# A change to a kernel

A Trainium2 kernel in raw Bass. Each change is traced through the code before it is run; then its result is given, and at the end why.

## The inputs

From the reference program:

~~~python
kernel_name = 'mk_prb_d1_jaxref_r8_d39e0a'
_drawn_inputs = setup_inputs
def setup_inputs(seed: int=0):
    np.random.seed(seed)
    _w = jnp.asarray
    def _L0_attn_setup():
        import jax, jax.numpy as jnp
        import numpy as np
        NUM_BUCKETS = 63
        def _rp_bucket(N):
            rel = jnp.arange(N)[None, :] - jnp.arange(N)[:, None]
            half = NUM_BUCKETS // 2
            return (jnp.clip(rel, -half, half) + half).astype(jnp.int32)
        key = jax.random.key(seed)
        ks = jax.random.split(key, 7)
        B, N, C, H = (4, 128, 128, 16)
        hd = C // H
        g = lambda k, shp, sc: jax.random.normal(k, shp, jnp.float32) * sc
        return {'x': g(ks[0], (B, N, C), 1.0), 'w_qkv': g(ks[1], (3 * C, C), C ** (-0.5)), 'w_proj': g(ks[2], (C, C), C ** (-0.5)), 'b_proj': jnp.zeros((C,), jnp.float32), 'rpe_q_table': g(ks[3], (H, hd, NUM_BUCKETS), 0.02), 'rpe_k_table': g(ks[4], (H, hd, NUM_BUCKETS), 0.02), 'rpe_v_table': g(ks[5], (H, NUM_BUCKETS, hd), 0.02)}
    _L0_attn_in = _L0_attn_setup()
    def _L0_ffn_setup():
        import jax, jax.numpy as jnp
        import numpy as np
        E = 64
        K = 6
        CAP = 64
        ROUTE_SCALE = 1.0
        key = jax.random.key(seed)
        ks = jax.random.split(key, 9)
        B, S, D, I = (2, 128, 128, 88)
        SI = 2 * I
        s = 0.02
        return {'x': jax.random.normal(ks[0], (B, S, D), jnp.float32), 'gate_w': jax.random.normal(ks[1], (E, D), jnp.float32) * s, 'gate_b': jnp.zeros((E,), jnp.float32), 'w1': jax.random.normal(ks[2], (E, I, D), jnp.float32) * s, 'w2': jax.random.normal(ks[3], (E, D, I), jnp.float32) * s, 'w3': jax.random.normal(ks[4], (E, I, D), jnp.float32) * s, 'ws1': jax.random.normal(ks[5], (SI, D), jnp.float32) * s, 'ws2': jax.random.normal(ks[6], (D, SI), jnp.float32) * s, 'ws3': jax.random.normal(ks[7], (SI, D), jnp.float32) * s}
    _L0_ffn_in = _L0_ffn_setup()
    _d = {'L0_attn_x': _L0_attn_in['x'], 'L0_attn_w_qkv': _L0_attn_in['w_qkv'], 'L0_attn_w_proj': _L0_attn_in['w_proj'], 'L0_attn_b_proj': _L0_attn_in['b_proj'], 'L0_attn_rpe_q_table': _L0_attn_in['rpe_q_table'], 'L0_attn_rpe_k_table': _L0_attn_in['rpe_k_table'], 'L0_attn_rpe_v_table': _L0_attn_in['rpe_v_table'], 'L0_ffn_gate_w': _L0_ffn_in['gate_w'], 'L0_ffn_gate_b': _L0_ffn_in['gate_b'], 'L0_ffn_w1': _L0_ffn_in['w1'], 'L0_ffn_w2': _L0_ffn_in['w2'], 'L0_ffn_w3': _L0_ffn_in['w3'], 'L0_ffn_ws1': _L0_ffn_in['ws1'], 'L0_ffn_ws2': _L0_ffn_in['ws2'], 'L0_ffn_ws3': _L0_ffn_in['ws3']}
    _x0 = _d['L0_attn_x']
    _d['L0_attn_x'] = jax.random.normal(jax.random.fold_in(jax.random.key(seed), 1), (4, 1024, 128), dtype=_x0.dtype)
    del _x0
    return _d
def setup_inputs(seed=0):
    import zlib
    import numpy as np
    out = dict(_drawn_inputs(seed))
    spreads = {'L0_attn_b_proj': (0.0, 0.367), 'L0_ffn_gate_b': (0.0, 0.8)}
    factors = {'L0_attn_rpe_q_table': 39.96,
     'L0_attn_rpe_k_table': 64.0,
     'L0_attn_rpe_v_table': 16.493,
     'L0_ffn_gate_w': 8.0,
     'L0_ffn_w1': 8.0,
     'L0_ffn_w2': 8.0,
     'L0_ffn_w3': 8.0,
     'L0_ffn_ws1': 8.0,
     'L0_ffn_ws2': 8.0,
     'L0_ffn_ws3': 8.0}
    for name, (base, spread) in spreads.items():
        noise = np.random.default_rng([zlib.crc32(name.encode()), seed]).standard_normal(out[name].shape)
        drawn = base * np.exp(spread * noise) if base else spread * noise
        out[name] = jnp.asarray(drawn.astype(out[name].dtype))
    for name, factor in factors.items():
        out[name] = (out[name] * factor).astype(out[name].dtype)
    return out
~~~

## The kernel

This version passes the check below. Parts that the changes do not touch are left out, as marked.

~~~python
from contextlib import ExitStack
import concourse.bass as bass
from concourse import mybir
F32 = mybir.dt.float32
BF16 = mybir.dt.bfloat16
I32 = mybir.dt.int32
ALU = mybir.AluOpType
ACT = mybir.ActivationFunctionType
AX = mybir.AxisListType
P = 128
COMBOS = 6
K_PART = [0, 0, 1, 1, 0, 2]
Q_PART = [0, 1, 0, 1, 2, 0]
TILE = 32
WIN = 3 * TILE
SPAN = 6 * TILE
# ... lines 17 to 33 stand in the diff
        eng.wait_ge(sem, value)
def span(lo, hi, half):
    lo, hi = max(lo, 512 * half), min(hi, 512 * half + 512)
# ... lines 37 to 46 left out
def program(nc, x, wqkvg, w_proj, b_proj, rk_far, rq_far, rk_dist, rq_dist, rv_rows, rv_far,
            gate_b, w13, w2, ws1, ws3, ws2, ident_c, tri_c, kconst_c, vmask_c, slot_c, out):
    B, N, C = x.shape
    T = B * N
    NB = T // P
    G = T // 512
    H = 16
    HD = C // H
    HEADS = B * H
    NJ = N // P
    E = gate_b.shape[1]
    I = w13.shape[3]
    QUADS = E // 4
    assert (T // 512) % 2 == 0 and QUADS % 2 == 0
    SC = float(HD) ** -0.5
    CAP = 64
    hm = 30
    LISTS = 25
    ctx = ExitStack()
    with ctx:
        def sb(name, shape, dt=F32):
            return ctx.enter_context(nc.sbuf_tensor(name, shape, dt))
        def sem(name):
# ... lines 70 to 83 stand in the diff
        X = sb("X", [P, NB, C])
        XNA = sb("XNA", [P, NB, C])
        VR = sb("VR", [P, B, NJ, H, HD])
        TV = sb("TV", [P, H, VARS, HD])
        PT = sb("PT", [P, TILE + NJ * N + TILE])
        tops = sb("tops", [P, 2, NJ, TILE])
        top = sb("top", [P, TILE])
        Q1 = sb("Q1", [ROWS, PAIR, N], BF16)
        K1 = sb("K1", [ROWS, PAIR, N], BF16)
        Q2 = sb("Q2", [ROWS, PAIR, N], BF16)
        K2 = sb("K2", [ROWS, PAIR, N], BF16)
        Qd = sb("Qd", [ROWS, N], BF16)
        Ka = sb("Ka", [ROWS, N], BF16)
        tabq = sb("tabq", [ROWS, P], BF16)
        tabk = sb("tabk", [ROWS, P], BF16)
        WT = sb("WT", [P, PAIR, 2 * N])
        Vst = sb("Vst", [P, 2, NJ, VARS, 9])
        dq_e = sb("dq_e", [P, N])
        dq_s = sb("dq_s", [P, N])
        ajp = sb("ajp", [P, 3, NJ, P], BF16)
# ... lines 104 to 130 left out
        def cut(t, at, shape, dt=F32):
# ... lines 132 to 141 left out
        at = 0
        QB = NB // 4
        RB, at = cut(ew2, 0, [P, QB, E])
        RV66, at = cut(ew, 0, [P, QB, E + 2])
# ... lines 146 to 151 left out
        QP = [QP0]
        KP = [cut(TOEf, 0, [P, 3, 512], BF16)[0]]
        CP = [cut(TOEf, 768, [P, 3, 512], BF16)[0]]
# ... lines 155 to 162 left out
        Z, fz = cut(PT, fz, [P, 1024])
# ... lines 164 to 168 left out
        WTb = WTf.bitcast(BF16).rearrange("p (r s j n) -> p r s j n", r=PAIR, s=4, j=NJ)
        at = 0
        HG, at = cut(WTf, at, [P, 2, 512])
        wq_s, at = cut(WTf, at, [P, 3 * C + E])
        ws1_s, at = cut(WTf, at, [P, 2 * I])
        ws3_s, at = cut(WTf, at, [P, 2 * I])
        ws2_s, at = cut(WTf, at, [P, 2, C])
        bp_s, at = cut(WTf, at, [P, C])
        cqk, at = cut(WTf, at, [P, 2, 2 * H])
        st6, at = cut(WTf, at, [P, NB, 6])
        mean, at = cut(WTf, at, [P, NB])
        rstd, at = cut(WTf, at, [P, NB])
        tmpn, at = cut(WTf, at, [P, 2, NB])
        assert at <= 3072
        ygf = yg[:, :]
        at = 0
        gb_s, at = cut(ygf, at, [P, E])
        trib, at = cut(ygf, at, [P, P], BF16)
        rmax, at = cut(ygf, at, [P, NB])
        rsum, at = cut(ygf, at, [P, NB])
        top8, at = cut(ygf, at, [P, NB, 8])
        pcol, at = cut(ygf, at, [P, 1])
# ... lines 191 to 212 left out
        EG = [dq_e[0:I, 256 * p:256 * p + 256] for p in range(2)]
        EY = [dq_s[:, 512 * p:512 * p + 256].rearrange("p (a n) -> p a n", n=P) for p in range(2)]
        Y = XNA
# ... lines 216 to 223 stand in the diff
        stats_ready, rstd_ready = sem("stats_ready"), sem("rstd_ready")
        xn_ready, c_half = sem("xn_ready"), sem("c_half")
        xt_psum, xt_ready, qk_psum, qf_ready, kf_ready = (
            sem("xt_psum"), sem("xt_ready"), sem("qk_psum"), sem("qf_ready"), sem("kf_ready"))
        vg_psum, vg_copied = sem("vg_psum"), sem("vg_copied")
        sh_psum, sh_silu, sh_ready, z_psum, z_added = (
            sem("sh_psum"), sem("sh_silu"), sem("sh_ready"), sem("z_psum"), sem("z_added"))
        c_psum, cf_ready, cqk_scaled = sem("c_psum"), sem("cf_ready"), sem("cqk_scaled")
        q_cut, k_cut, c_cut, stacks_out = sem("q_cut"), sem("k_cut"), sem("c_cut"), [sem("stacks_out0"), sem("stacks_out1")]
        tv_psum, tv_ready, tabs_cut, tabs_out = (
            sem("tv_psum"), sem("tv_ready"), sem("tabs_cut"), sem("tabs_out"))
        route_max, route_exp, scores_ready, key_ready, key_psum, key_read, lists_ready, lists_psum, tok_read, tok_ready, pt_free = (
            sem("route_max"), sem("route_exp"), sem("scores_ready"), sem("key_ready"), sem("key_psum"), sem("key_read"),
            sem("lists_ready"), sem("lists_psum"), sem("tok_read"), sem("tok_ready"), sem("pt_free"))
        exb_zeroed = sem("exb_zeroed")
        list_of, halves_ready, halves_in = sem("list_of"), sem("halves_ready"), sem("halves_in")
        rows_out, y_in, acc_added, acc_in = sem("rows_out"), [sem(f"y_in{n}") for n in range(4)], sem("acc_added"), sem("acc_in")
        rows1_in, rows2_in, qd_in, ka_in = sem("rows1_in"), sem("rows2_in"), sem("qd_in"), sem("ka_in")
        wt_in = [sem(f"wt_in{q}") for q in range(CHUNKS)]
        s1_ready, s1_read, s2_ready, s2_read = (
            sem("s1_ready"), sem("s1_read"), sem("s2_ready"), sem("s2_read"))
        top_ready, top_psum, top_read, mparts_ready, mrow_in = (
            sem("top_ready"), sem("top_psum"), sem("top_read"), sem("mparts_ready"), sem("mrow_in"))
        dq_psum, dq_copied, dq_out, dq_in = sem("dq_psum"), sem("dq_copied"), sem("dq_out"), sem("dq_in")
        aj_psum, aj_high, aj_copied, aj_mid, aj_parts, aj_out = (
            sem("aj_psum"), sem("aj_high"), sem("aj_copied"), sem("aj_mid"), sem("aj_parts"), sem("aj_out"))
        win_in, toe_in, toe_out = [sem("win_in0"), sem("win_in1")], sem("toe_in"), sem("toe_out")
        y_psum, ym_ready = sem("y_psum"), sem("ym_ready")
        v_ready, pv_done, o_copied, fin_psum, on_ready = (
            sem("v_ready"), sem("pv_done"), sem("o_copied"), sem("fin_psum"), sem("on_ready"))
        ex_T, ex_Tc, ex_h, ex_silu, ex_g, ex_y, ex_yc, ex_out = (
            sem("ex_T"), sem("ex_Tc"), sem("ex_h"),
            sem("ex_silu"), sem("ex_g"), sem("ex_y"), sem("ex_yc"), [sem("ex_out0"), sem("ex_out1")])
        w13_in = [sem(f"w13_in{k}") for k in range(SETS)]
        w2_in = [sem(f"w2_in{k}") for k in range(SETS)]
        xb_in = [sem(f"xb_in{k}") for k in range(SETS)]
        rel_done = sem("rel_done")
        y_added = sem("y_added")
        pj_T, pj_Tc, pj_y, pj_add, stored = (
            sem("pj_T"), sem("pj_Tc"), sem("pj_y"), sem("pj_add"), sem("stored"))
# ... lines 264 to 276 left out
        def after(g, count, n=1):
# ... lines 278 to 291 left out
                          ).then_inc(w2_in[k], 16)
        def place(h):
            pair, r = divmod(h, 2 * H)
# ... lines 295 to 305 stand in the diff
        @block.sync
        def _(sp):
            def parts_out(dst, src, part, sem_):
                for n in range(0, COMBOS, 2):
                    a, b = part[n], part[n + 1]
                    s = src[:, a:a + 1, :].ap
# ... lines 312 to 317 stand in the diff
                sp.dma_start(X[:, n * g:n * g + n, :], xv[:, n * g:n * g + n, :]).then_inc(x_in, 16)
            for dst, src in ((tres[:, 0, :], rk_dist), (tres[:, 1, :], rq_dist), (ident[:, :], ident_c)):
                sp.dma_start(dst, src).then_inc(tabs_in, 16)
            for dst, src in ((wq_s, wqkvg), (ws1_s, ws1), (ws3_s, ws3), (wp[:, :], w_proj),
                             (cqk[:, 0, :], rk_far), (cqk[:, 1, :], rq_far)):
                sp.dma_start(dst, src).then_inc(w_in, 16)
            sp.dma_start(ws2_s[0:I], ws2.rearrange("c i d -> i c d")).then_inc(w_in, 16)
            sp.dma_start(rvr_s, rv_rows.rearrange("m h d -> m (h d)")).then_inc(w_in, 16)
            sp.dma_start(rev_s, rows(ident_c, 3, [[1, P], [1, P]])).then_inc(w_in, 16)
# ... lines 327 to 331 left out
            parts_out(tab_stack[:, :, 0, :], tprt[:, :, 0, :], K_PART, tabs_out)
            parts_out(tab_stack[:, :, 1, :], tprt[:, :, 1, :], Q_PART, tabs_out)
            sp.wait_ge(zero_set, 1)
            sp.wait_ge(tv_ready, 1)
            edge = (REACH - DIST) // 2
            sp.dma_start(toe_d[:, 0:edge, :].rearrange("h m d -> h (m d)"), Z[0:H, 0:edge * HD]).then_inc(toe_out, 16)
            sp.dma_start(rows(toe_d, (edge + DIST) * HD, [[8 * HD, edge // 8], [REACH * HD, H], [1, 8 * HD]]),
# ... lines 339 to 356 stand in the diff
            for p in range(2):
# ... lines 358 to 397 stand in the diff
                if on(-1) and fresh(h - 1):
                    wait(sp, y_psum, h - 1)
# ... lines 400 to 412 stand in the diff
                    for n in range(3):
                        sp.dma_start(Q2[ROW_M + n:ROW_M + n + 1, h % PAIR, :].rearrange("p (c j) -> p c j", j=TILE),
                                     mparts[:, n, :]).then_inc(mrow_in, 16)
                if on(2):
# ... lines 417 to 430 stand in the diff
                    n = 2 * (C + E)
                    sp.wait_ge(exb_zeroed, 1)
                    sp.dma_start(acc_d.rearrange("(p a) c -> p (a c)", p=P)[:, n * h:n * h + n],
                                 exb[:, :, :].rearrange("p a c -> p (a c)")).then_inc(acc_zeroed, 16)
# ... lines 435 to 437 left out
                if 0 <= h + 2 < 28 and (h + 2) % 7 == 0:
                    q = (h + 2) // 7
# ... lines 440 to 452 stand in the diff
                    load_w2(sp, {13: 1, 16: 2}[h])
                if h == 22:
# ... lines 455 to 457 left out
                    load_w2(sp, 3)
                if h == 24:
# ... lines 460 to 470 stand in the diff
            load_w13(sp, SETS - 1)
            load_w2(sp, SETS - 1)
# ... lines 473 to 486 left out
            sp.wait_ge(dq_out, 16 * HEADS)
# ... lines 488 to 491 left out
            sp.wait_ge(stored, 16 * G)
        @block.gpsimd
# ... lines 494 to 503 stand in the diff
            pool.memset(tabk[:, :], 0.0)
            for J in range(2):
                pool.memset(Vst[:, J, :, :, :], 1.0)
            pool.memset(zcol[:, :], 0.0).then_inc(zcol_set, 1)
            pool.sem_inc(pads_set, 1)
            pool.wait_ge(zcol_set, 1)
            zero_row = zcol[:, :].broadcast_to([P, 512])
            pool.wait_ge(c_in, 16)
            def group(g, p, k2):
# ... lines 513 to 516 left out
                gstep(pool.tensor_tensor(KR, KF, KP[p][:, 0, :], ALU.subtract), 1)
                gstep(pool.tensor_tensor(KP[p][:, 1, :], KR, zero_row, ALU.add), 2)
                gstep(pool.tensor_tensor(KR, KR, KP[p][:, 1, :], ALU.subtract), 3)
                pool.tensor_tensor(KP[p][:, 2, :], KR, zero_row, ALU.add).then_inc(k_cut, 1)
                pool.wait_ge(c_half, g + 1)
                gstep(pool.tensor_tensor(CR[0:64, :], CR[0:64, :], CP[p][0:64, 1, :], ALU.subtract), 4)
                pool.tensor_tensor(CP[p][0:64, 2, :], CR[0:64, :], zero_row[0:64, :], ALU.add).then_inc(c_cut, 1)
# ... lines 524 to 534 left out
            def combine(n, half):
                pool.wait_ge(y_in[n // 8], 16)
                wait(pool, acc_added, 16 * (2 * n + half))
# ... lines 538 to 541 left out
            def window(h, part):
                pool.wait_ge(pv_done, NJ * h + 4 * part + 4)
                if part == 0:
                    wait(pool, y_psum, h)
                base = PT[:, 4 * part * (N + P):4 * part * (N + P) + SPAN]
                src = rows(base, base.offset, [list(base.ap[0]), [N + P, 4], [1, SPAN]])
                pool.tensor_copy(WP[:, 4 * part:4 * part + 4, :], src).then_inc(win_in[part], 1)
            def iteration(i, c, peeled):
# ... lines 550 to 552 left out
                if 0 <= h - 1 - hm < tiles:
                    combine(h - 1 - hm, 1)
# ... lines 555 to 561 stand in the diff
                        pool.wait_ge(aj_copied, 2 * h + 7 + part)
                        pool.tensor_copy(low[:, 0], r1).then_inc(aj_mid, 1)
                        pool.wait_ge(aj_mid, 2 * h + 7 + part)
                        pool.tensor_tensor(low[:, 1], r1, low[:, 0], ALU.subtract).then_inc(aj_parts, 1)
                if 0 <= h - (hm - SETS + 1) < SETS - 1:
                    pool.wait_ge(tok_ready, 1)
                    pool.wait_ge(rows_out, ROWS_OUT)
                    pool.wait_ge(acc_zeroed, ACC_ZEROS)
                    dispatch(h - (hm - SETS + 1))
                m = h - hm
# ... lines 572 to 585 left out
            pool.wait_ge(y_psum, hm - 1)
# ... lines 587 to 594 left out
        def _(pe):
            def mm(o, l, r, start=True, stop=True):
                return pe.matmul(o, l, r, start=start, stop=stop, skip_group_check=True)
            pe.sem_inc(fin_psum, 1)
# ... lines 599 to 671 left out
            dq_turn = pe.alloc_register("dq_turn")
            aj_turn = pe.alloc_register("aj_turn")
            key_turn = pe.alloc_register("key_turn")
            key_head = pe.alloc_register("key_head")
            def own(sem_, value, per):
                wait(pe, sem_, value - per * gone[0])
# ... lines 678 to 762 left out
            def dq_free(h):
                wait(pe, dq_copied, min(h, HEADS))
            def aj_free(h):
                wait(pe, aj_copied, 2 * min(h, HEADS))
            def top_free(h):
                own(top_read, min(h, HEADS), 1)
            def fin_free(h):
                own(on_ready, min(h, HEADS), 1)
            def iteration(h, looped):
                on = lambda n: looped or 0 <= h + n < HEADS
                q_r, j_r = (None, None) if looped else routing(h)
                for s in range(SLOTS):
                    if s == 0 and j_r == 3:
# ... lines 776 to 781 stand in the diff
                    if not looped and projected(h, s):
                        project(projected(h, s), HEADS // 2)
                    if on(1):
                        first_unit(h + 1, s)
                    if s == 1 and on(0):
# ... lines 787 to 799 stand in the diff
                    if s >= LAG and on(0):
# ... lines 801 to 824 stand in the diff
                                J = 4 * part + a
                                pe.matmul(PS[:, bank, a * P:a * P + DIST], dq_s[0:DIST, J * P:(J + 1) * P],
                                          ident[0:DIST, 0:DIST], start=a == 0, stop=False, is_transpose=True,
                                          skip_group_check=True)
                            for a in range(4):
                                J = 4 * part + a
                                ins = mm(PS[:, bank, a * P:a * P + DIST], Ka[:, J * P:(J + 1) * P], tabk[:, 0:DIST],
# ... lines 832 to 844 stand in the diff
                                pe.wait_ge(win_in[part], h)
                        own(toe_in, 16 * sum(fresh(k) for k in range(h)), 8)
# ... lines 847 to 852 stand in the diff
                            pe.reg_add(key_head, key_head, 7)
                            pe.reg_add(key_turn, key_turn, 1)
                            keys_by_expert(key_turn)
                    if s == 13 and looped:
                        pe.reg_add(heads_done, heads_done, 1)
                        pe.reg_add(dq_turn, dq_turn, 1)
                        pe.reg_add(aj_turn, aj_turn, 2)
                    if s == 15 and on(-1):
                        own(ym_ready, h, 1)
                        for q in range(4):
                            ins = mm(PS[TILE * q:TILE * q + HD, 4 + (h - 1) % 2, 0:256], ysel[:, q // 2, :],
# ... lines 864 to 869 left out
            def pairs(h, n, keys_done):
# ... lines 871 to 875 left out
                with nc.Fori(0, n, engines=[pe.engine], hint_back_edge=True, head_slot={pe.engine: 0}):
                    iteration(h, True)
                    iteration(h + 1, True)
                    pe.sem_inc(s1_read, -2 * SLOTS)
                    pe.sem_inc(s2_read, -2 * SLOTS)
                    pe.sem_inc(rows1_in, -2 * ROWS_IN)
                    pe.sem_inc(rows2_in, -2 * ROWS_IN)
                    for q in range(CHUNKS):
                        pe.sem_inc(wt_in[q], -2 * WINDOWS)
                    pe.sem_inc(mrow_in, -2 * 48)
                    pe.sem_inc(v_ready, -2)
                    pe.sem_inc(o_copied, -2)
                    pe.sem_inc(top_ready, -2)
                    pe.sem_inc(top_read, -2)
                    pe.sem_inc(on_ready, -2)
# ... lines 891 to 898 stand in the diff
            pairs(2, (LISTS - 1) // 2, 1)
            for h in range(LISTS + 1, hm):
                iteration(h, False)
            pe.wait_ge(dq_copied, hm + 4)
            own(s1_read, SLOTS * (hm + 1), SLOTS)
            own(s2_read, SLOTS * hm - LAG, SLOTS)
# ... lines 905 to 911 left out
            def hidden(e):
# ... lines 913 to 916 left out
                for m in range(4):
                    for w in range(2):
                        half, a = m // 2, m % 2
                        at = a * P + half * CAP
# ... lines 921 to 926 left out
            for e in range(QUADS):
# ... lines 928 to 935 left out
                for m in range(4):
                    half, a = m // 2, m % 2
# ... lines 938 to 946 left out
        def _(act):
# ... lines 948 to 953 left out
            def group(g, p, k2):
# ... lines 955 to 959 left out
                act.activation(QP[p][:, 0, :], PS[:, 1, :], ACT.Copy, scale=SC).then_inc(qf_ready, 1)
# ... lines 961 to 963 left out
                act.activation(KP[p][:, 0, :], PS[:, 2, :], ACT.Copy).then_inc(kf_ready, 1)
# ... lines 965 to 973 left out
                act.activation(CP[p][0:64, 0, :], PS[0:64, 1, :], ACT.Copy).then_inc(cf_ready, 1)
# ... lines 975 to 981 left out
            def keys_out(q):
                act.wait_ge(key_psum, q + 1)
                wait(act, list_of, q)
                act.activation(KT[:, CAP:CAP + 512], PS[:, 7, :], ACT.Copy).then_inc(key_read, 1)
# ... lines 986 to 989 left out
            def exps(i, c, u):
                h = 4 * i + c
                act.wait_ge(s2_ready, SLOTS * h + u + 1)
                J, half = u // 2, u % 2
                if isinstance(h, int) and h == 0 and u == 0:
                    act.wait_ge(pt_free, 1)
                if half == 0:
                    wait(act, pv_done, NJ * (h - 1) + J + 1)
                    wait(act, win_in[J // 4], h)
                act.activation(PT[:, TILE + N * J + 512 * half:TILE + N * J + 512 * half + 512],
                               PS[:, 2 + u % 2, :], ACT.Exp).then_inc(s2_read, 1)
            def project(groups):
                for g in groups:
                    act.wait_ge(pj_T, g + 1)
                    wait(act, pj_y, g - 1)
                    act.activation(CT[:, g % 2, :].rearrange("p (t q x) -> p q t x", q=4, x=TILE),
                                   PS[:, g % 2, :].rearrange("p (q t x) -> p q t x", q=4, x=TILE), ACT.Copy).then_inc(pj_Tc, 1)
            def iteration(i, c, peeled):
                h = 4 * i + c
                on = lambda n: (not peeled) or 0 <= c + n < HEADS
# ... lines 1010 to 1023 stand in the diff
                    if s == 12 and routing(h)[1] == 0:
                        route_exps(routing(h)[0])
# ... lines 1026 to 1029 left out
                    if s >= LAG and on(0):
                        exps(i, c, s - LAG)
                    if s < LAG and on(-1):
                        exps(i, c - 1, s + SLOTS - LAG)
                    if s == 4 and on(-2):
# ... lines 1035 to 1039 left out
            act.wait_ge(y_psum, hm - 1)
            act.wait_ge(dq_out, 16 * (hm + 4))
            def copy_columns(e, p):
                act.wait_ge(ex_T, e + 1)
                wait(act, ex_h, e - 1)
                act.activation(XBT[p], PS[:, p, 0:256], ACT.Copy).then_inc(ex_Tc, 1)
            def silu(e, p):
# ... lines 1047 to 1053 stand in the diff
            for e in range(QUADS):
                if e + 1 < QUADS:
                    silu(e + 1, (e + 1) % 2)
# ... lines 1057 to 1064 left out
        def _(dve):
            n = [0]
            def step(ins):
# ... lines 1068 to 1077 stand in the diff
            ins.then_inc(bn_done, 1)
            dve.wait_ge(bn_done, 1)
            step(dve.tensor_copy(tmpn[:, 0, :], st6[:, :, 1]))
# ... lines 1081 to 1088 left out
            dve.sem_inc(stats_ready, 1)
# ... lines 1090 to 1102 left out
            def far_half(g, p, gstep):
                dve.wait_ge(cf_ready, g + 1)
                gstep(dve.tensor_tensor(CR[0:64, :], CF[0:64, :], CP[p][0:64, 0, :], ALU.subtract))
                dve.tensor_copy(CP[p][0:64, 1, :], CR[0:64, :]).then_inc(c_half, 1)
            def group(g, p, k2):
# ... lines 1108 to 1121 left out
                dve.tensor_copy(QP[p][:, 2, :], QR).then_inc(q_cut, 1)
                dve.wait_ge(vg_psum, g + 1)
                for a in range(2):
                    src = PS[:, 3 + a, 0:384].rearrange("p (q n) -> p q n", q=2)
# ... lines 1126 to 1230 left out
            def tokens(part):
                key, tok, empty, dump = (tok_f[:, k, :] for k in range(4))
# ... lines 1233 to 1244 left out
                if part == 3:
                    for half in range(2):
                        at, other = slice(CAP * half, CAP * half + CAP), slice(CAP - CAP * half, P - CAP * half)
# ... lines 1248 to 1259 left out
            dve.sem_inc(psum_zeroed, 1)
            def iteration(i, c, peeled):
                h = 4 * i + c
                on = lambda m: (not peeled) or 0 <= c + m < HEADS
                for s in range(SLOTS):
# ... lines 1265 to 1275 left out
                    if s == 1 and on(0):
# ... lines 1277 to 1281 left out
                        dve.tensor_reduce(mx[:, 0, :], PS[0:TILE, 6, 0:P].rearrange("p (g j) -> p j g", g=4), AX.X, ALU.max,
# ... lines 1283 to 1289 left out
                    if s == 4 and on(0):
                        wait(dve, pv_done, NJ * (h - 1))
                        b, kind = place(h)
                        v = VR[:, b, :, kind, :]
# ... lines 1294 to 1300 stand in the diff
                        dve.reciprocal(rden[:, :, :], o[:, :, :, HD]).then_inc(rden_ready, 1)
                        dve.wait_ge(rden_ready, h - 1)
                        b, kind = place(hh)
# ... lines 1304 to 1311 stand in the diff
                        dve.tensor_tensor(dst, src, ajp[:, 0, 4 * part:4 * part + 4, 0:DIST],
                                          ALU.subtract).then_inc(aj_copied, 1)
                    if s == 13 and on(-1):
                        dve.wait_ge(y_psum, h)
                        wait(dve, rel_done, h - 1)
                        dve.tensor_tensor(Ym[:, :].rearrange("p (m x) -> p m x", x=8),
                                          PS[:, 6, :].rearrange("p (m x) -> p m x", x=8),
                                          ymask[:, :].unsqueeze(1).broadcast_to([P, 64, 8]),
# ... lines 1320 to 1327 left out
                if c == -1:
                    dve.wait_ge(zeros_out, ZEROS)
                    dve.wait_ge(toe_out, 48)
                    for p in range(2):
                        dve.wait_ge(stacks_out[p], STORES * (G // 2))
                    dve.memset(PT[:, 0:TILE], 0.0)
                    dve.memset(PT[:, TILE + NJ * N:], 0.0).then_inc(pt_free, 1)
            steps = iterations(dve, iteration)
            next(steps)
            dve.wait_ge(dq_out, 16 * (hm + 4))
# ... lines 1338 to 1341 left out
            def weighted(e):
# ... lines 1343 to 1345 left out
                for a in range(2):
                    for half in range(2):
                        at = slice(CAP * half, CAP * half + CAP)
# ... lines 1349 to 1355 stand in the diff
                    silu(e + 1, (e + 1) % 2, 0)
                weighted(e)
            for p in range(2):
# ... lines 1359 to 1362 left out
def kernel(**inputs):
# ... lines 1364 to 1367 left out
    H, HD, NBK = a["attn_rpe_q_table"].shape
    C = H * HD
    E, D = a["ffn_gate_w"].shape
    I = a["ffn_w1"].shape[1]
# ... lines 1372 to 1427 left out
~~~

## The check

Each version is built for the chip and then run in the instruction-level simulator with its race detector on. The run must end, and the outputs must be finite and agree with the reference within bounds. A version can fail by a data race, a semaphore race, a deadlock, NaN or inf, wrong values, a read of memory that it has not written, or a refusal by the build. The simulator fills memory that was never written with NaN and refuses most reads of bytes that still belong to an earlier tile.

## Change 1, to the kernel above

~~~diff
--- before.py
+++ after.py
@@ -17,17 +17,19 @@
 REACH = SPAN + P - 1
 VARS = 2
 DIST = 4 * TILE - 1
-ROW_M = 64
-ROW_L = 73
+ROW_M = 8
+ROW_S = 11
+ROW_L = 65
 ROW_K = 73
-ROWS = 79
-FAR = ROWS - ROW_M
+ROWS = 71
+IMAGE = ROWS - ROW_S
 LOW = DIST - 1
 DROW = 1024 + 128
 SLOTS = 16
 LAG = 6
 PAIR = 2
 CHUNKS = 4
+PITCH = 1024 + TILE
 BIG = 1.0e30
 def wait(eng, sem, value):
     if not isinstance(value, int) or value > 0:
@@ -70,14 +72,12 @@
             return ctx.enter_context(nc.semaphore(name))
         def dram(name, shape, dt=F32):
             return nc.dram_tensor(name, shape, dt, kind="Internal").ap()
-        q_stack = dram("q_stack", [H * HD, COMBOS, T], BF16)
-        k_stack = dram("k_stack", [H * HD, COMBOS, T], BF16)
-        q_far = dram("q_far", [H, 6, T], BF16)
-        k_far = dram("k_far", [H, 6, T], BF16)
+        q_img = dram("q_img", [H, IMAGE, T], BF16)
+        k_img = dram("k_img", [H, IMAGE, T], BF16)
         tab_stack = dram("tab_stack", [H * HD, COMBOS, 2, P], BF16)
-        dq_d = dram("dq_d", [P, DROW])
+        dq_d = dram("dq_d", [2, P, DROW])
         toe_d = dram("toe_d", [H, REACH, HD])
-        aj_d = dram("aj_d", [3, 3, P, N], BF16)
+        aj_d = dram("aj_d", [3, 4 * WIN * PITCH], BF16)
         xn_d = dram("xn_d", [T, C + E])
         acc_d = dram("acc_d", [T + P, C])
         yb_d = dram("yb_d", [E * CAP, C])
@@ -216,8 +216,8 @@
         PS = ctx.enter_context(nc.psum_tensor("PS", [P, 8, 512], F32))
         MISC = PS[:, 6:8, :].rearrange("p a b -> p (a b)")
         w_in, x_in, c_in, tabs_in = sem("w_in"), sem("x_in"), sem("c_in"), sem("tabs_in")
-        zero_set, zeros_out, acc_zeroed, zcol_set = (
-            sem("zero_set"), sem("zeros_out"), sem("acc_zeroed"), sem("zcol_set"))
+        zero_set, zeros_out, ones_out, acc_zeroed, zcol_set = (
+            sem("zero_set"), sem("zeros_out"), sem("ones_out"), sem("acc_zeroed"), sem("zcol_set"))
         psum_zeroed, pads_set = sem("psum_zeroed"), sem("pads_set")
         dve_step, cut_step = sem("dve_step"), sem("cut_step")
         bn_done, max_step, rden_ready = sem("bn_done"), sem("max_step"), sem("rden_ready")
@@ -295,11 +295,12 @@
             return 2 * pair + r % 2, r // 2
         def rows(t, offset, pattern):
             return bass.AP(t.tensor, offset, pattern)
-        ROWS_IN = 16 * 5
-        TABLES = 16 * 2
-        WINDOWS = 16 * 3
-        STORES = 16 * (3 + 3 + 4)
-        ZEROS = 16 * 2
+        ROWS_IN = 16 * 2
+        TABLES = 16 * 3
+        WINDOWS = 16
+        AJ_OUT = 16 * 3
+        STORES = 16 * (2 * COMBOS + 4)
+        ZEROS = 16 * 4
         ACC_ZEROS = 16 * ((T + P) // (2 * (C + E)))
         ROWS_OUT = 16 * (G + 4)
         block = ctx.enter_context(nc.Block())
@@ -312,6 +313,10 @@
                     view = bass.AP(src.tensor, src[:, a:a + 1, :].offset,
                                    [list(s[0]), [(b - a) * src.ap[1][0], 2], list(s[-1])])
                     sp.dma_start(dst[:, n:n + 2, :], view).then_inc(sem_, 16)
+            def rows_out_of(img, tok, src, part, sem_):
+                for n in range(COMBOS):
+                    sp.dma_start(img[:, 0:COMBOS * HD, tok].rearrange("h (d n) t -> h d n t", n=COMBOS)[:, :, n, :],
+                                 src[:, part[n], :]).then_inc(sem_, 16)
             xv = x.rearrange("b (j p) c -> p (b j) c", p=P)
             for g in range(4):
                 n = NB // 4
@@ -339,18 +344,25 @@
                          dq_e[0:edge // 8, :].rearrange("p (h x) -> p h x", h=H)).then_inc(toe_out, 16)
             sp.dma_start(toe_d[:, edge:edge + DIST, :].rearrange("h m d -> m h d"),
                          Ym[0:DIST, 0:C].rearrange("p (h d) -> p h d", h=H)).then_inc(toe_out, 16)
-            sp.dma_start(dq_d[:, 0:64], Z[:, 0:64]).then_inc(zeros_out, 16)
-            sp.dma_start(dq_d[:, 64 + N:DROW], Z[:, 0:DROW - 64 - N]).then_inc(zeros_out, 16)
+            for k in range(2):
+                sp.dma_start(dq_d[k, :, 0:64], Z[:, 0:64]).then_inc(zeros_out, 16)
+                sp.dma_start(dq_d[k, :, 64 + N:DROW], Z[:, 0:DROW - 64 - N]).then_inc(zeros_out, 16)
+            sp.wait_ge(pads_set, 2)
+            for half in range(2):
+                tok = slice(half * (T // 2), (half + 1) * (T // 2))
+                ones = Q2[0:H, :, :].rearrange("p a n -> p (a n)").unsqueeze(1).broadcast_to([H, 3, 2 * N])
+                for img, row in ((q_img, 48), (q_img, 57), (k_img, 51), (k_img, 54)):
+                    sp.dma_start(img[:, row:row + 3, tok], ones).then_inc(ones_out, 16)
             def stores(g, p, k2):
                 tok = bass.ds(g * 512, 512)
                 sp.wait_ge(q_cut, g + 1)
-                parts_out(q_stack[:, :, tok], QP[p], Q_PART, stacks_out[p])
+                rows_out_of(q_img, tok, QP[p], Q_PART, stacks_out[p])
                 sp.wait_ge(k_cut, g + 1)
-                parts_out(k_stack[:, :, tok], KP[p], K_PART, stacks_out[p])
+                rows_out_of(k_img, tok, KP[p], K_PART, stacks_out[p])
                 sp.wait_ge(c_cut, g + 1)
                 for m in range(2):
-                    sp.dma_start(q_far[:, 3 * m:3 * m + 3, tok], CP[p][16 * m:16 * m + 16, :, :]).then_inc(stacks_out[p], 16)
-                    sp.dma_start(k_far[:, 3 * m:3 * m + 3, tok], CP[p][32 + 16 * m:48 + 16 * m, :, :]).then_inc(stacks_out[p], 16)
+                    sp.dma_start(q_img[:, 51 + 3 * m:54 + 3 * m, tok], CP[p][16 * m:16 * m + 16, :, :]).then_inc(stacks_out[p], 16)
+                    sp.dma_start(k_img[:, 48 + 9 * m:51 + 9 * m, tok], CP[p][32 + 16 * m:48 + 16 * m, :, :]).then_inc(stacks_out[p], 16)
             for g in range(G):
                 stores(g, g % 2, g // 2)
             sp.wait_ge(zeros_out, ZEROS)
@@ -358,40 +370,42 @@
                 sp.wait_ge(stacks_out[p], STORES * (G // 2))
             sp.wait_ge(tabs_out, 96)
             sp.wait_ge(toe_out, 48)
-            sp.wait_ge(pads_set, 2)
+            sp.wait_ge(ones_out, 16 * 8)
             sp.wait_ge(psum_zeroed, 1)
             def load_rows(h, Qx, Kx, rows_in):
                 (b, hh), r = place(h), h % PAIR
                 tok = slice(b * N, b * N + N)
-                sp.dma_start(Qx[0:48, r, :], q_stack[hh * HD:hh * HD + HD, :, tok].rearrange("d n t -> (d n) t")).then_inc(rows_in, 16)
-                sp.dma_start(Kx[0:48, r, :], k_stack[hh * HD:hh * HD + HD, :, tok].rearrange("d n t -> (d n) t")).then_inc(rows_in, 16)
-                sp.dma_start(Qx[ROW_M + 6:ROW_M + 12, r, :], q_far[hh, :, tok]).then_inc(rows_in, 16)
-                for m, row in ((0, ROW_M + 3), (1, ROW_M + 12)):
-                    sp.dma_start(Kx[row:row + 3, r, :], k_far[hh, 3 * m:3 * m + 3, tok]).then_inc(rows_in, 16)
+                sp.dma_start(Qx[ROW_S:ROWS, r, :], q_img[hh, :, tok]).then_inc(rows_in, 16)
+                sp.dma_start(Kx[ROW_S:ROWS, r, :], k_img[hh, :, tok]).then_inc(rows_in, 16)
             def load_dq(h):
                 b, hh = place(h)
                 tok = slice(b * N, b * N + N)
-                sp.dma_start(Qd[0:48, :], q_stack[hh * HD:hh * HD + HD, :, tok].rearrange("d n t -> (d n) t")).then_inc(qd_in, 16)
-                sp.dma_start(tabq[0:48, :], tab_stack[hh * HD:hh * HD + HD, :, 0, :].rearrange("d n p -> (d n) p")).then_inc(qd_in, 16)
+                wait(sp, dq_psum, h)
+                sp.dma_start(Qd[0:48, :], q_img[hh, 0:48, tok]).then_inc(qd_in, 16)
+                if h % 2 == 0:
+                    sp.dma_start(tabq[0:48, :], tab_stack[hh * HD:hh * HD + HD, :, 0, :].rearrange("d n p -> (d n) p")).then_inc(qd_in, 16)
             def load_aj(h):
                 b, hh = place(h)
                 tok = slice(b * N, b * N + N)
-                sp.dma_start(Ka[0:48, :], k_stack[hh * HD:hh * HD + HD, :, tok].rearrange("d n t -> (d n) t")).then_inc(ka_in, 16)
-                sp.dma_start(tabk[0:48, :], tab_stack[hh * HD:hh * HD + HD, :, 1, :].rearrange("d n p -> (d n) p")).then_inc(ka_in, 16)
+                wait(sp, aj_psum, 2 * h)
+                sp.dma_start(Ka[0:48, :], k_img[hh, 0:48, tok]).then_inc(ka_in, 16)
+                if h % 2 == 0:
+                    sp.dma_start(tabk[0:48, :], tab_stack[hh * HD:hh * HD + HD, :, 1, :].rearrange("d n p -> (d n) p")).then_inc(ka_in, 16)
+            def load_distances(h):
+                sp.wait_ge(dq_out, 16 * (h + 1))
+                wait(sp, aj_parts, 2 * h)
+                sp.dma_start(dq_s[:, :], rows(dq_d, (h % 2) * P * DROW + 1, [[DROW + 1, P], [1, N]])).then_inc(dq_in, 16)
             def load_windows(t, q):
                 if not 0 <= t < HEADS:
                     return
-                sp.wait_ge(aj_out, 16 * (t + 1))
+                sp.wait_ge(aj_out, AJ_OUT * (t + 1))
                 wait(sp, s2_ready, SLOTS * (t - 2) + 4 * q + 4)
                 if t == 1:
                     sp.wait_ge(s1_ready, 4 * q + 1)
-                for part in range(3):
-                    sp.dma_start(WTb[TILE * part:TILE * part + TILE, t % PAIR, :, 2 * q:2 * q + 2, :].rearrange("p s j n -> p s (j n)"),
-                                 shear(t % 3, part, 2 * q, 2)).then_inc(wt_in[q], 16)
+                shear = rows(aj_d, (t % 3) * 4 * WIN * PITCH + TILE - 1 + 2 * P * q, [[PITCH - 1, WIN], [WIN * PITCH, 4], [1, 2 * P]])
+                sp.dma_start(WTb[0:WIN, t % PAIR, :, 2 * q:2 * q + 2, :].rearrange("p s j n -> p s (j n)"), shear).then_inc(wt_in[q], 16)
             def load_results(n):
                 sp.dma_start(Y[:, 8 * n:8 * n + 8, :], yb_d[n * 1024:(n + 1) * 1024, :].rearrange("(a p) c -> p a c", p=P)).then_inc(y_in[n], 16)
-            def shear(p, part, J, n):
-                return rows(aj_d, (3 * p + part) * P * N + TILE - 1 + P * J, [[N - 1, TILE], [TILE * N, 4], [1, P * n]])
             def iteration(i, c, peeled):
                 h = 4 * i + c
                 on = lambda n: (not peeled) or 0 <= c + n < HEADS
@@ -400,13 +414,8 @@
                     own = toe_d[bass.ds(place(h - 1)[1], 1), 0:SPAN, :].rearrange("a v d -> a (v d)")
                     sp.dma_start(TOE[:, :, :].rearrange("p a b -> p (a b)"),
                                  rows(own, own.offset, [[HD, P], [1, SPAN * HD]])).then_inc(toe_in, 16)
-                if on(3):
-                    sp.wait_ge(dq_out, 16 * (h + 4))
-                    wait(sp, aj_parts, 2 * h + 6)
-                    sp.dma_start(dq_s[:, :], rows(dq_d, 1, [[DROW + 1, P], [1, N]])).then_inc(dq_in, 16)
-                if on(4):
-                    wait(sp, dq_psum, h + 4)
-                    load_dq(h + 4)
+                if h == hm:
+                    load_distances(h + 3)
                 load_windows(h + 1, 2)
                 if on(0):
                     sp.wait_ge(mparts_ready, h + 1)
@@ -417,14 +426,20 @@
                     if h + 1 >= 0:
                         sp.wait_ge(s1_ready, SLOTS * (h + 1) + 1)
                     load_rows(h + 2, Q1, K1, rows1_in)
+                if on(4):
+                    sp.wait_ge(dq_copied, h + 5)
+                    wait(sp, aj_psum, 2 * (h + 3))
+                    sp.dma_start(dq_d[h % 2, :, 64:64 + N], dq_e[:, :]).then_inc(dq_out, 16)
                 load_windows(h + 1, 3)
-                if on(4):
-                    wait(sp, aj_psum, 2 * (h + 4))
-                    load_aj(h + 4)
                 if on(1):
                     if h >= 0:
                         sp.wait_ge(s2_ready, SLOTS * h + 1)
                     load_rows(h + 1, Q2, K2, rows2_in)
+                if on(5):
+                    load_dq(h + 5)
+                if on(4) and h + 4 > 0:
+                    load_aj(h + 4)
+                load_windows(h + 2, 0)
                 if h - hm in (3, 9, 15):
                     load_results((h - hm + 3) // 6)
                 if 0 <= h < (T + P) // (2 * (C + E)):
@@ -440,13 +455,16 @@
                     sp.wait_ge(scores_ready, q + 1)
                     sp.dma_start(xn_d[q * QB * P:(q + 1) * QB * P, C:C + E].rearrange("(a p) e -> p a e", p=P),
                                  LG[:, QB * q:QB * q + QB, :]).then_inc(rows_out, 16)
-                load_windows(h + 2, 0)
                 if on(3):
                     t = h + 3
                     sp.wait_ge(aj_parts, 2 * t + 2)
                     if t > 2:
                         sp.wait_ge(s1_ready, SLOTS * (t - 3) + 13)
-                    sp.dma_start(aj_d[t % 3].rearrange("n p x -> p n x"), ajp[:, :, :, :].rearrange("p n j d -> p n (j d)")).then_inc(aj_out, 16)
+                    for part in range(3):
+                        sp.dma_start(rows(aj_d, (t % 3) * 4 * WIN * PITCH + part * TILE * (PITCH - 1), [[WIN * PITCH, 4], [PITCH, TILE], [1, N]]),
+                                     ajp[:, part, :, :].rearrange("p j d -> p (j d)")).then_inc(aj_out, 16)
+                if on(4) and h != hm - 1:
+                    load_distances(h + 4)
                 if h in (13, 16):
                     sp.wait_ge(rows_out, 16 * (G + 3))
                     load_w13(sp, {13: 1, 16: 2}[h])
@@ -460,11 +478,9 @@
                     sp.wait_ge(key_psum, 4)
                     load_w13(sp, 0)
                     load_w2(sp, 0)
-                if on(4):
-                    sp.wait_ge(dq_copied, h + 5)
-                    wait(sp, aj_psum, 2 * (h + 4))
-                    sp.dma_start(dq_d[:, 64:64 + N], dq_e[:, :]).then_inc(dq_out, 16)
                 load_windows(h + 2, 1)
+            load_dq(0)
+            load_aj(0)
             steps = iterations(sp, iteration)
             next(steps)
             sp.wait_ge(y_psum, hm - 1)
@@ -494,10 +510,8 @@
         def _(pool):
             pool.memset(Z, 0.0).then_inc(zero_set, 1)
             pool.dma_start(trib, tri_c).then_inc(c_in, 16)
-            pool.memset(K1[0:ROW_M, :, :], 0.0)
-            pool.memset(K2[0:ROW_M, :, :], 0.0)
             pool.memset(Ka[:, :], 0.0)
-            pool.memset(Q1[0:ROW_M, :, :], 1.0)
+            pool.memset(Q1[:, :, :], 0.0)
             pool.memset(Q2[:, :, :], 1.0)
             pool.memset(Qd[:, :], 0.0)
             pool.memset(tabq[:, :], 0.0)
@@ -555,7 +569,7 @@
                 if 0 <= h - 1 < HEADS:
                     window(h - 1, 1)
                 if 0 <= h + 3 < HEADS:
-                    wait(pool, aj_out, 16 * (h + 3))
+                    wait(pool, aj_out, AJ_OUT * (h + 3))
                     for part in range(2):
                         low = ajp[:, 1:3, 4 * part:4 * part + 4, 0:DIST]
                         r1 = dq_s[:, 512 * part:512 * part + 512].rearrange("p (a n) -> p a n", n=P)[:, :, 0:DIST]
@@ -776,6 +790,7 @@
                         pe.wait_ge(key_read, q_r + 1)
                     if s == 2 and h == LISTS + 1:
                         dq_free(h + 4)
+                        aj_free(h + 3)
                         lists_by_slot()
                     if s == 4 and h == LISTS + 1:
                         pe.wait_ge(tok_read, 1)
@@ -787,13 +802,17 @@
                         own(top_ready, h + 1, 1)
                         if not looped:
                             dq_free(h + 4)
+                            aj_free(h + 3)
+                            fin_free(h - 2)
                         pe.transpose(PS[0:TILE, 6, 0:P], top[:, :], ident[:, :]).then_inc(top_psum, 1)
-                    if s == 11 and on(4):
-                        own(qd_in, TABLES * (h + 5), TABLES)
-                        fin_free(h - 1)
-                        if not looped:
-                            top_free(h + 1)
-                            aj_free(h + 4)
+                    if s == 4 and on(4):
+                        own(qd_in, TABLES * ((h + 4) // 2) + (TABLES if h % 2 else 32), TABLES // 2)
+                        top_free(h + 1)
+                        if looped:
+                            pe.wait_ge(key_read, key_turn)
+                        else:
+                            fin_free(h - 2)
+                            aj_free(h + 3)
                         for a in range(2):
                             ins = mm(MISC[:, 512 * a:512 * a + 512], tabq[:, :], Qd[:, 512 * a:512 * a + 512])
                         ins.then_inc(dq_psum, 1)
@@ -801,24 +820,25 @@
                         second_unit(h, s - LAG)
                     if s < LAG and on(-1):
                         second_unit(h - 1, s + SLOTS - LAG)
-                    if s == 9 and on(-2):
+                    if s == 11 and on(-2):
                         if looped:
                             pe.wait_ge(aj_copied, aj_turn)
                         else:
                             aj_free(h + 4)
                             top_free(h + 1)
+                            dq_free(h + 5)
                         own(o_copied, h - 1, 1)
                         for a in range(2):
                             ins = pe.transpose(MISC[:, a * P:a * P + P], Oev[:, h % 2, a * P:a * P + P], ident[:, :])
                         ins.then_inc(fin_psum, 1)
-                    if s == 5 and on(3):
-                        top_free(h + 1)
+                    if s == 8 and on(3):
                         if looped:
-                            pe.wait_ge(key_read, key_turn)
+                            pe.wait_ge(dq_copied, dq_turn)
                         else:
-                            dq_free(h + 4)
+                            top_free(h + 1)
+                            dq_free(h + 5)
                         own(dq_in, 16 * (h + 4), 16)
-                        own(ka_in, TABLES * (h + 4), TABLES)
+                        own(ka_in, TABLES * ((h + 3) // 2) + (32 if h % 2 else TABLES), TABLES // 2)
                         for part in range(2):
                             bank = 6 + part
                             for a in range(4):
@@ -832,13 +852,12 @@
                                          start=False)
                             ins.then_inc(aj_psum, 1)
                     if s == 13 and on(-1):
+                        fin_free(h - 1)
                         if looped:
-                            pe.wait_ge(dq_copied, dq_turn)
                             for part in range(2):
                                 pe.wait_ge(win_in[part], heads_done)
                         else:
                             top_free(h + 1)
-                            fin_free(h - 1)
                             aj_free(h + 4)
                             dq_free(h + 5)
                             for part in range(2):
@@ -847,6 +866,7 @@
                         near()
                     if s == 13 and j_r == 2:
                         dq_free(h + 5)
+                        aj_free(h + 4)
                         keys_by_expert(q_r)
                     if s == 13 and looped and h < hm:
                         with pe.If_eq(heads_done, key_head):
@@ -891,8 +911,8 @@
                     pe.sem_inc(ym_ready, -2)
                     pe.sem_inc(dq_in, -2 * 16)
                     pe.sem_inc(toe_in, -16)
-                    pe.sem_inc(qd_in, -2 * TABLES)
-                    pe.sem_inc(ka_in, -2 * TABLES)
+                    pe.sem_inc(qd_in, -TABLES)
+                    pe.sem_inc(ka_in, -TABLES)
                 gone[0] += 2 * n
             for h in range(-4, 2):
                 iteration(h, False)
@@ -1010,14 +1030,14 @@
                 for s in range(SLOTS):
                     if projected(h if peeled else -1, s):
                         project(projected(h, s))
-                    if s == 11 and on(4):
+                    if s == 4 and on(4):
                         act.wait_ge(dq_psum, h + 5)
                         wait(act, dq_out, 16 * (h + 4))
                         act.activation(dq_e[:, :], MISC, ACT.Copy).then_inc(dq_copied, 1)
-                    if s in (5, 6) and on(3):
-                        part = s - 5
+                    if s in (8, 9) and on(3):
+                        part = s - 8
                         act.wait_ge(aj_psum, 2 * h + 7 + part)
-                        wait(act, aj_out, 16 * (h + 3))
+                        wait(act, aj_out, AJ_OUT * (h + 3))
                         act.activation(ajp[:, 0, 4 * part:4 * part + 4, 0:DIST],
                                        PS[:, 6 + part, :].rearrange("p (a n) -> p a n", n=P)[:, :, 0:DIST],
                                        ACT.Copy).then_inc(aj_high, 1)
@@ -1047,7 +1067,7 @@
                 act.wait_ge(ex_h, e + 1)
                 wait(act, ex_g, e - 1)
                 act.activation(EH[p], PS[0:I, 2 + p, 0:256], ACT.Silu).then_inc(ex_silu, 1)
-            act.wait_ge(aj_out, 16 * (hm + 3))
+            act.wait_ge(aj_out, AJ_OUT * (hm + 3))
             copy_columns(0, 0)
             silu(0, 0)
             copy_columns(1, 1)
@@ -1068,10 +1088,10 @@
                 n[0] += 1
                 ins.then_inc(dve_step, 1)
                 dve.wait_ge(dve_step, n[0])
-            dve.memset(K1[ROW_M:ROWS, :, :], 1.0)
-            dve.memset(K2[ROW_M:ROWS, :, :], 1.0)
-            step(dve.memset(Q1[ROW_M:ROWS, :, :], 1.0))
-            dve.memset(Q1[ROW_M:ROW_M + 3, :, :], 0.0).then_inc(pads_set, 1)
+            dve.memset(K1[0:ROW_S, :, :], 1.0)
+            step(dve.memset(K2[0:ROW_S, :, :], 1.0))
+            dve.memset(K1[0:ROW_M, :, :], 0.0)
+            dve.memset(K2[0:ROW_M, :, :], 0.0).then_inc(pads_set, 1)
             dve.wait_ge(x_in, 64)
             for k in range(NB):
                 ins = dve.bn_stats(st6[:, k, :], X[:, k, :])
@@ -1294,7 +1314,7 @@
                         t = TV[:, bass.ds(kind, 1), :, :].rearrange("p h v d -> p (h v) d")
                         dve.tensor_tensor(Vst[:, c % 2, :, :, 0:HD], v.unsqueeze(2).broadcast_to([P, NJ, VARS, HD]),
                                           t.unsqueeze(1).broadcast_to([P, NJ, VARS, HD]), ALU.add).then_inc(v_ready, 1)
-                    if s == 9 and on(-2):
+                    if s == 11 and on(-2):
                         hh = h - 2
                         dve.wait_ge(fin_psum, h)
                         o = MISC[:, 0:256].rearrange("p (a q e) -> p q a e", a=2, q=4)
@@ -1304,8 +1324,8 @@
                         dst = VR[:, b, :, kind, :].rearrange("p (q a) d -> p q a d", a=2)
                         dve.tensor_tensor(dst, o[:, :, :, 0:HD], rden[:, :, :].unsqueeze(3).broadcast_to([P, 4, 2, HD]),
                                           ALU.mult).then_inc(on_ready, 1)
-                    if s in (6, 7) and on(3):
-                        part = s - 6
+                    if s in (9, 10) and on(3):
+                        part = s - 9
                         dve.wait_ge(aj_high, 2 * h + 7 + part)
                         src = PS[:, 6 + part, :].rearrange("p (a n) -> p a n", n=P)[:, :, 0:DIST]
                         dst = dq_s[:, 512 * part:512 * part + 512].rearrange("p (a n) -> p a n", n=P)[:, :, 0:DIST]
@@ -1349,7 +1369,7 @@
                         n = C + 2 * e + a + tiles * half
                         ins = dve.tensor_scalar(EY[p][at, a, :], PS[at, 6 + p, a * C:(a + 1) * C], XB[k][at, a, n:n + 1], None, ALU.mult)
                 ins.then_inc(ex_yc, 1)
-            dve.wait_ge(aj_out, 16 * (hm + 3))
+            dve.wait_ge(aj_out, AJ_OUT * (hm + 3))
             silu(0, 0, 0)
             for e in range(QUADS):
                 if e + 1 < QUADS:
~~~

### Trace

1. Hunks in order.
- Constants: ROW_M 64→8, ROW_S=11, ROW_L 65, ROWS 71, IMAGE 60, PITCH 1056; FAR goes.
- DRAM: `q_img`/`k_img` replace four stacks; `dq_d` gets two slots; `aj_d` becomes 3 × 4·96·1056.
- Semaphore `ones_out` added; ROWS_IN 32, TABLES 48, WINDOWS 16, AJ_OUT 48, STORES 256, ZEROS 64.
- SP: `rows_out_of`, the ones DMAs, new loaders, and a new order of loads inside an iteration.
- Pool/DVE: memsets of Q1, K1, K2 change.
- PE/ACT/DVE: dq moves to slot 4, aj to 8–10, fin to 11; banks 6 and 7.
- PE loop rebasing of `qd_in`, `ka_in`.

2. Row layout. Image rows 0–59 land on partitions 11–70 through `Qx[ROW_S:ROWS, r, :]`. Q has ones at 48–50 and 57–59, far parts at 51–56. K has far parts at `48 + 9 * m` (48–50, 57–59) and ones at 51–56. Each far part meets ones. Partitions 8–10: K2 ones against the `mrow_in` rows, Q1 zeros. Partitions 0–7: K is zero. The products match the old set. Every new memset starts at partition 0.

3. ROW_K stays 73 although ROWS is 71, and FAR is gone. No printed line uses either; any use would be in left-out lines, so no finding rests on them.

4. Store shapes. `rows_out_of` writes [16,8,512] from [128,512]: partition h·8+d goes to row d·6+n, the old `(d n)` order. The passing mrow DMA already pairs [1,32,32] with [32,32], so unequal factoring of dims builds. Counts: 6+6+4 = 16 DMAs per group, 256, equal to STORES. Zeros: 2·2 DMAs = 64. Ones: 2·4 = 8 DMAs, waited as 16·8. The ones source is Q2[0:16], 2048 elements, and T/2 = 2048.

5. Are Q2's ones written before the DMA reads them? Pool does `pool.memset(Q2[:, :, :], 1.0)`, then five further kinds of memset ending in zcol, then `pool.sem_inc(pads_set, 1)`, ahead of `wait_ge(zcol_set, 1)`. SP now reads after `sp.wait_ge(pads_set, 2)`. Previously the first DMA touching these buffers also followed the k_cut chain, which comes after zcol_set. The Trainium skill warns that an increment on a sequencer-only instruction is no completion signal. Whether `sem_inc` is such an instruction is not printed. SP has also waited on `tv_ready` beforehand, whose producers are left out. Possible exposure, not proven.

6. DVE's K1 and K2: ones to 0:11, then zeros to 0:8. The `step` wait sits on the K2 memset, after K1's. The skill gives the DVE a strict FIFO queue, so K1's ones are covered by that wait. `pads_set` rides on the last memset. Closed.

7. Counts on `qd_in`. Even head: Qd and tabq, 32; odd: 16. Head 0 waits 32, head 1 waits 48, head 2 waits 48+32 = 80. The PE expression for k=h+4 gives TABLES·(k//2) plus 32 or 48: agreed. `ka_in` with k=h+3 inverts the parity test, and agrees. The loop takes off 48 per two heads, matching TABLES//2 = 24 per head for even `gone[0]`. `place` gives heads 2m and 2m+1 one `hh`, so sharing the table is right. A load is issued only after `wait(sp, dq_psum, h)`, so a later load cannot fill an earlier wait.

8. Heads covered. `load_dq(0)` and `load_aj(0)` are explicit; iteration −4 loads dq head 1 and skips aj head 0; iteration −3 loads aj head 1. `load_distances(h+4)` starts with head 0 at −4. At h = hm−1 it is skipped, and at h = hm `load_distances(h + 3)` gives the same head 33, after the expert phase used dq_s as EY. No gap or repeat.

9. `dq_d` reuse. Head h+4 goes to slot h%2, last used by head h+2. `wait(sp, aj_psum, 2 * (h + 3))` means aj of h+2 ended, which itself waited `dq_in`. The sheared read's last column is 1+127+1023 = 1151 < 1152. Closed.

10. `aj_d` addresses. Part n starts at n·32·1055 = 33760n; row 31 of part 0 covers 32736–33759, touching but not overlapping part 1. Part 2 ends at 101279 < 96·1056 = 101376. Reads: 31+256q+1055w+x, that is row r, column 31−r+256q+x. Correct positions.

11. Does the read touch unwritten bytes? For q=3, r=0, x=255 the column is 1054, while only 0–1023 is stored. Columns 1024–1054 are pitch padding that no printed DMA writes; the old pitch-N layout read the next row's data there. Those bytes reach WT block J=7 at columns n ≥ 97+r. Useful distances run to DIST−1 = 126, so n ≤ 95 for every r (31+95 = 126). In the old layout, columns from 97+r on held other blocks' values, so a correct consumer could not use them. The PE slice of WTb is left out. If it takes 96 columns, the padding is carried but never consumed. A DMA that merely copies NaN padding may still be objected to; this stays a risk.

12. Banks 6–7, looped order: top, dq (4), aj (8), fin (11), y (13).
- dq over top: `top_free(h + 1)`; over the previous keys: `key_read, key_turn`; previous y: `own(ym_ready, h, 1)` at slot 15.
- aj over dq: `dq_copied, dq_turn`. The register is h+5 until its slot-13 add, as at its old use.
- fin over aj: `aj_copied, aj_turn`, added at slot 13 too.
- - y over fin: `fin_free(h - 1)`, now outside the branch.
Unrolled trips have explicit dq, aj, fin and top waits; lists gain `aj_free(h + 3)`. No unordered pair found.

13. Is there a cycle? Take middle trip h=10. SP: window chunk 2 of head 11 needs s2_ready 156 (PE slot 1); Q1 rows need slot 0; dq store needs slot 4; chunk 3 needs s2_ready 160 (slot 5); Q2 rows need slot 6; `load_dq(15)` slot 4; `load_aj(14)` slot 8; chunk 0 of head 12 s2_ready 164 (slot 9); aj store after slots 8–10. PE needs chunk 2 at slot 8 and chunk 3 at slot 12, both issued after earlier slots only. PE's slot 8 needs head 13's distances from trip 9. ACT's dq copy in slot 4 waits only on dq_psum and the previous trip's store. No cycle.

14. Start and end. At h=−1, `load_windows(1, 0)` waits s1_ready 1 and chunk 1 waits 5; PE reaches slot 4 with chunk 1 of head 0 from trip −2. Chunk 2 of head 0 leaves at the start of trip −1. Fine. ACT, DVE and Pool `aj_out` waits all carry AJ_OUT. A next head's three stores come only after `load_windows(h + 2, 0)` waited for all earlier ones, so 48 per head is unambiguous.

15. Weighing. No certain failure follows. Ranked risks: the Q2 read behind `pads_set` (step 5), which is met first, then the unwritten padding (step 11). The riskiest new access is the 96-row sheared read; its useful columns close at 126 within the stored block. A pass is forecast, with moderate confidence.

Verdict before the run: it passes the check (chance of passing: 66 in 100).

### Result

The version failed with a data race.

~~~text
RaceCondition: Single-core race (core 0)
READ(Q2) without proper synchronization with prior op WRITE(Q2) which is Pool instruction #9, but this READ is only synchronized with Pool instructions through #5. The current op is SDMA packets on HWDGE queue of SP (qSPDynamicHW) engines 0,1,2,3,4,5,6,7,8,9,10,11,12,13,14,15 (#33 on engine 0).
Prior Instruction I-2899 :  PL Memset out=[dt.bfloat16@Q2_set:[[2048, 71], [1, 2048]]] mode=Const constant=16256 
Current Instruction I-89 :  SP DMACopy wait:S[pads_set]>=2 out=[dt.bfloat16@q_img_set+196608:[[245760, 16], [4096, 3], [1, 2048]]] in=[dt.bfloat16@Q2_set:[[2048, 16], [0, 3], [1, 2048]]] queue=qSPDynamicHW mode=Copy oob_is_err=True cce_op=AluOpType.bypass single_packet=False ant_dge_precooked=True  update:S[ones_out]+=16
~~~

## Trying a fix

Step 5 found this: Pool memset #9 fills Q2, `pool.sem_inc(pads_set, 1)` signals without its completion, and SP's new ones DMA, knowing Pool only through #5, reads Q2. The DMA must also wait for `zcol_set`, which the last Pool memset raises on completion, before reading Q2.

~~~diff
--- before.py
+++ after.py
@@ -349,4 +349,5 @@
                 sp.dma_start(dq_d[k, :, 64 + N:DROW], Z[:, 0:DROW - 64 - N]).then_inc(zeros_out, 16)
             sp.wait_ge(pads_set, 2)
+            sp.wait_ge(zcol_set, 1)
             for half in range(2):
                 tok = slice(half * (T // 2), (half + 1) * (T // 2))
~~~

The increment of `zcol_set` rides on a Pool memset issued after Q2's, so its completion covers #9 and the other pad fills. `zcol_set` depends on nothing from SP, hence no cycle, and no printed line lowers it. A second fault may now show: the sheared read of `aj_d` reaches pitch columns 1024 to 1054 that no printed DMA writes. That leaves moderate confidence. Chance of passing: 70 in 100.

The patched version produced NaN or inf.

~~~text
NonfiniteError: aj_d has 5952 nan elements, 6.0546875%
~~~

### A second try, on top of the first

The Q2 race is gone; the first patch closed it, and the padding risk of step 11, which it hid, now shows. The message says that `aj_d` yields 5952 nan elements, 6.0546875%, which is a read of 96·4·256 = 98304 elements. For q = 3 the sheared read takes columns 799−r+x of row r, so 31−r of them lie at or past 1024. Over 32 rows that is 496; times 3 parts and 4 residues, 5952. The new PITCH of 1056 left those columns unwritten, since the stores write only N columns, whereas the old pitch N met other rows' data. A repair can supply finite bytes in columns 1024 to 1054 of rows 0 to 30, in every slot, before the first read. Filling them once keeps the single 96-row load; row 31 needs none, its padding being the next part's data.

~~~diff
--- before.py
+++ after.py
@@ -301,5 +301,5 @@
         AJ_OUT = 16 * 3
         STORES = 16 * (2 * COMBOS + 4)
-        ZEROS = 16 * 4
+        ZEROS = 16 * 7
         ACC_ZEROS = 16 * ((T + P) // (2 * (C + E)))
         ROWS_OUT = 16 * (G + 4)
@@ -350,4 +350,7 @@
             sp.wait_ge(pads_set, 2)
             sp.wait_ge(zcol_set, 1)
+            for part in range(3):
+                sp.dma_start(rows(aj_d, part * TILE * (PITCH - 1) + N, [[WIN * PITCH, 12], [PITCH, TILE - 1], [1, TILE - 1]]),
+                             Q1[0:12, 0, 0:(TILE - 1) * (TILE - 1)].rearrange("p (a x) -> p a x", x=TILE - 1)).then_inc(zeros_out, 16)
             for half in range(2):
                 tok = slice(half * (T // 2), (half + 1) * (T // 2))
~~~

Three DMAs zero every padding element that the sheared read can reach, across 3 slots times 4 residues, and end at offset 32734 of a part, before row 31. Q1 holds Pool's bf16 zeros, complete under `zcol_set`. Seven DMAs now match ZEROS, on which SP waits before its iterations and so before loading Q1. The risks are a left-out setup use of Q1's bytes, a left-out count on `zeros_out`, and an error in values that the NaN hid. Chance of passing: 80 in 100.

The patched version passed the check.

The run confirms both patches together; the patched version was not run on a chip. They cure both faults and give up only a wait on `zcol_set` and three setup DMAs. Issuing `pool.sem_inc(pads_set, 1)` after `pool.wait_ge(zcol_set, 1)` would be another place for the first, untested. The "4 residues" of the second try are four groups of 32 consecutive partitions, by `[[WIN * PITCH, 4], [PITCH, TILE], [1, N]]`; the count stands. Row 31 needs no fill for another reason than the one given: its read ends at column 1023. For the last part its padding is not another part's data. Its remarks on left-out uses were guesses.

## Why change 1 failed

The PSUM page of the Trainium skill decides the race: semaphore ops run on the sequencer, which waits only for earlier instructions to be dispatched, so a bare increment is no completion signal.

Before the change these lines were harmless: SP's first accesses to Q2 came after `stores`, which waits `k_cut`, and Pool increments that after `pool.wait_ge(zcol_set, 1)`. The wait on `zcol_set` works because each Q7 core works in order and completion needs all eight.

The second fault falls under the check's fill of never-written memory with NaN: here the DMA that reads such bytes of `aj_d` as bf16 is refused for its nan elements, even where step 11 puts the byte outside the useful distances. The check refuses the copy itself.

By the first rule a chip could copy stale bytes into the ones rows; that is not run.

The trace in hindsight. Step 5 found the pair and the route by which the old code was safe, then left it open with "Whether `sem_inc` is such an instruction is not printed" and "Possible exposure, not proven". The skill settles it: its PSUM page lists "nop, sem ops" as sequencer-only. Of the wait on `tv_ready` the step rightly said that the producers are left out; the message shows that it did not order Pool's Q2 memset before the read. The printed `pool.wait_ge(zcol_set, 1)` after the bare increment shows that completion was awaited separately. Step 15 then said "No certain failure follows", ranked an exposed access as a mere risk and forecast a pass; that is the false step.

Step 11's padding arithmetic holds, and the first try's run shows that the gap fails the check once the race is gone. The step left it as a risk because the columns might not be consumed; the read alone was enough. Whether any instruction consumes those columns stands in left-out lines, so it is not shown that the zeros change a result on a chip; they do make every byte of the copy a written one.

To carry over. When a change moves a DMA's read of a memset buffer earlier, check that the waits before it lead back, directly or through other engines, to an increment attached to that memset or to a later instruction of the same engine that implies its completion; a bare `sem_inc` behind the memset, with no wait for its completion and no explicit drain between them, does not order it. When a change widens a row pitch, check that everything a sheared read takes from the padding has been written.
